# A change to a kernel

A Trainium2 kernel in Tile for eight cores. Each change is traced through the code before it is run; then its result is given, and at the end why.

## The inputs

From the reference program:

~~~python
kernel_name = 'mk_metaformer_d1_conv_nhwc256_r2_303303'
~~~

The reference program's inputs, by name, type and shape, before any split over the cores:

~~~text
x: bfloat16 [1, 64, 128, 128]
L0_conv_ln_w: bfloat16 [64, 128, 128]
L0_conv_ln_b: bfloat16 [64, 128, 128]
L0_conv_wq: bfloat16 [128, 64]
L0_conv_wk: bfloat16 [128, 64]
L0_conv_wv: bfloat16 [128, 64]
L0_conv_wb: bfloat16 [4, 64]
L0_conv_wg_w: bfloat16 [128, 64]
L0_conv_wg_b: bfloat16 [128]
L0_conv_wrep_w: bfloat16 [64, 128]
L0_conv_wrep_b: bfloat16 [64]
L0_ffn_Wg: bfloat16 [128, 8]
L0_ffn_bg: bfloat16 [8]
L0_ffn_W1: bfloat16 [8, 128, 512]
L0_ffn_b1: bfloat16 [8, 512]
L0_ffn_W2: bfloat16 [8, 512, 128]
L0_ffn_b2: bfloat16 [8, 128]
~~~

## The kernel

This version passes the check below.

~~~python
from contextlib import ExitStack
import concourse.bass as bass
import concourse.tile as tile
from concourse import mybir
from concourse.libnrt import PhysicalAddress, get_dma_mask_from_physical, logical_to_physical_core_id
from concourse.masks import make_identity
F32 = mybir.dt.float32
BF16 = mybir.dt.bfloat16
AF = mybir.ActivationFunctionType
ALU = mybir.AluOpType
AX = mybir.AxisListType
GROUPS = [list(range(8))]
NODE = 128
PSUM = bass.MemoryType.PSUM
def input_shard_spec():
    every = ("core_a", "core_b", "hbm")
    return {
        "x": (None, None, every, None),
        "L0_conv_ln_w": (None, every, None),
        "L0_conv_ln_b": (None, every, None),
    }
def kernel(tc, ins, outs):
    nc = tc.nc
    out = outs[0]
    V, S, T, G = nc.vector, nc.scalar, nc.tensor, nc.gpsimd
    def w(name):
        return ins["L0_" + name]
    with ExitStack() as es:
        const = es.enter_context(tc.tile_pool(name="const", bufs=1))
        work = es.enter_context(tc.tile_pool(name="work", bufs=2))
        es1 = es.enter_context(ExitStack())
        ps = {"a": es1.enter_context(tc.tile_pool(name="psA", bufs=3, space=PSUM)),
              "b": es1.enter_context(tc.tile_pool(name="psB", bufs=2, space=PSUM))}
        def bankA(shape, dt, name):
            return ps["a"].tile(shape, dt, name=name, tag="a")
        def bankB(shape, dt, name):
            return ps["b"].tile(shape, dt, name=name, tag="b")
        def bankY(shape, dt, name):
            return ps["y"].tile(shape, dt, name=name, tag="y")
        PE, ACT, DVE = mybir.EngineType.PE, mybir.EngineType.Activation, mybir.EngineType.DVE
        es.enter_context(tc.manual_schedule(engines={PE, ACT, DVE, mybir.EngineType.Pool}))
        ones = const.tile([128, 512], BF16, name="ones")
        V.memset(ones[:], 1.0)
        xs = const.tile([128, 8, 128], BF16, name="xs")
        lw = const.tile([128, 8, 128], BF16, name="lw")
        lb = const.tile([128, 8, 128], BF16, name="lb")
        for dst, src in ((xs, ins["x"][0]), (lw, w("conv_ln_w")), (lb, w("conv_ln_b"))):
            for ih in range(2):
                (nc.sync, nc.scalar)[ih].dma_start(out=dst[64 * ih:64 * ih + 64], in_=src[:, 8 * ih:8 * ih + 8, :])
            if dst is xs:
                S.preload_act_table_set("natural_log_exp_and_others")
        wn = const.tile([128, 4, 2, 64], BF16, name="wn")
        wb_n = const.tile([4, 2, 64], BF16, name="wb_n")
        wrep_n = const.tile([64, 128], BF16, name="wrep_n")
        gbr = const.tile([128, 128], BF16, name="gbr")
        rb16 = const.tile([128, 1], BF16, name="rb16")
        b1n = const.tile([32, 128], BF16, name="b1n")
        b2 = const.tile([8, 128], BF16, name="b2")
        Wg = const.tile([128, 8], BF16, name="Wg")
        bg = const.tile([1, 8], BF16, name="bg")
        W1 = const.tile([128, 8, 512], BF16, name="W1")
        W2 = const.tile([128, 8, 4, 128], BF16, name="W2")
        ident = const.tile([128, 128], BF16, name="ident")
        make_identity(nc, ident[:])
        V.memset(gbr[:], 0.0)
        for n, k in ((2, "wq"), (3, "wk"), (None, "wb"), (0, "wv"), (1, "wg_w")):
            G.dma_start(out=wb_n[:] if n is None else wn[:, n],
                        in_=w("conv_" + k)[:, :].unsqueeze(1).broadcast_to([4 if n is None else 128, 2, 64]))
        for ih in range(2):
            nc.sync.dma_start(out=gbr[64 * ih:64 * ih + 1, :], in_=w("conv_wg_b")[:].unsqueeze(0))
        for ih in range(2):
            nc.sync.dma_start(out=rb16[64 * ih:64 * ih + 64], in_=w("conv_wrep_b")[:].unsqueeze(1))
        nc.sync.dma_start(out=wrep_n[:], in_=w("conv_wrep_w")[:, :])
        nc.sync.dma_start(out=Wg[:], in_=w("ffn_Wg")[:, :])
        nc.sync.dma_start(out=bg[:], in_=w("ffn_bg")[:].unsqueeze(0))
        nc.sync.dma_start(out=b1n[:], in_=w("ffn_b1")[:, :].rearrange("e (c p) -> (e c) p", p=128))
        nc.sync.dma_start(out=b2[:], in_=w("ffn_b2")[:, :])
        onesf = const.tile([128, 128], F32, name="onesf")
        V.memset(onesf[:], 1.0)
        mhalf = const.tile([128, 4], F32, name="mhalf")
        V.memset(mhalf[:], -0.5)
        eps1 = const.tile([128, 1], F32, name="eps1")
        V.memset(eps1[:], 1e-6)
        eps2 = const.tile([128, 1], F32, name="eps2")
        V.memset(eps2[:], 1e-5)
        VT = const.tile([128, 16, 4, 33], BF16, name="VT")
        V.memset(VT[:, :, :, 32:33], 1.0)
        nms = const.tile([128, 8, 32], BF16, name="nms")
        V.memset(nms[:], 0.0)
        nmT = const.tile([128, 2, 128], BF16, name="nmT")
        V.memset(nmT[:], 0.0)
        dum = bankB([128, 512], F32, "dum")
        def busy(n, dst=dum[:], cols=512):
            for _ in range(n):
                T.matmul(dst, lhsT=ones[:, 0:128], rhs=ones[:, 0:cols], start=True, stop=True, skip_group_check=True)
        def stats(src, name):
            n = src.shape[1]
            st = work.tile([128, n, 6], F32, name=name + "st")
            mv = work.tile([128, n, 2], F32, name=name + "mv")
            for il in range(n):
                V.bn_stats(out=st[:, il, :], in_=src[:, il, :])
            for il in range(n):
                V.bn_aggr(out=mv[:, il, :], in_=st[:, il, :])
            return mv
        mv = stats(xs, "c")
        ln = work.tile([128, 8], F32, name="ln")
        ve = work.tile([128, 8], F32, name="ve")
        rs = work.tile([128, 8], F32, name="rs")
        wT = const.tile([128, 4, 128], BF16, name="wT")
        wr = const.tile([128, 4, 128], BF16, name="wr")
        wbT = const.tile([128, 4], BF16, name="wbT")
        S.activation(ln[:], mv[:, :, 1], AF.Ln, bias=eps1[:])
        S.activation(rs[:], ln[:], AF.Exp, scale=-0.5)
        busy(11)
        pT = bankB([128, 2, 128], BF16, "pT")
        for n in range(2):
            T.transpose(pT[:, n, :], wn[:, 2 + n, :, :].rearrange("o t c -> o (t c)"), ident[:])
        busy(3)
        pB = bankA([128, 4], BF16, "pB")
        T.transpose(pB[:], wb_n[:].rearrange("o t c -> o (t c)"), ident[0:4, 0:4])
        S.copy(wbT[:], pB[:])
        S.mul(wT[:, 2], pT[:, 0], float(32 ** -0.5))
        S.copy(wT[:, 3], pT[:, 1])
        y2b = work.tile([128, 8], F32, name="y2b")
        y2s = work.tile([128, 1], F32, name="y2s")
        V.tensor_scalar_add(ve[:], mv[:, :, 1], 1e-6)
        V.reciprocal(ve[:], ve[:])
        V.scalar_tensor_tensor(out=y2b[:], in0=ve[:], scalar=1.0, in1=mv[:, :, 1], op0=ALU.mult, op1=ALU.mult, accum_out=y2s[:])
        pv = bankA([16, 1], F32, "pv")
        T.matmul(pv[:], lhsT=onesf[:, 0:16], rhs=y2s[:], start=True, stop=True)
        vmsg = work.tile([16, 1], F32, name="vmsg")
        vall = work.tile([128, 1], F32, name="vall")
        bmsg = const.tile([16, 512], BF16, name="bmsg")
        Ball = const.tile([128, 512], BF16, name="Ball")
        BTall = const.tile([128, 4, 8, 16], BF16, name="BTall")
        yw = const.tile([128, 8, 128], BF16, name="yw")
        nmr = work.tile([128, 8], F32, name="nmr")
        V.scalar_tensor_tensor(out=nmr[:], in0=mv[:, :, 0], scalar=-1.0, in1=rs[:], op0=ALU.mult, op1=ALU.mult)
        pbt0 = bankA([128, 2, 512], F32, "pbt0")
        def bias_mm(src, at, ic):
            for il in range(4 * ic, 4 * ic + 4):
                for ih in range(2):
                    p = slice(64 * ih, 64 * ih + 64)
                    T.matmul(pbt0[:, ih, at + 4 * il:at + 4 * il + 4], lhsT=src[p, il, :], rhs=wbT[p, :], start=True, stop=True)
        for ic in range(2):
            bias_mm(lb, 32, ic)
        Cb = work.tile([128, 2, 32], F32, name="Cb")
        def yrow(il, eng=V):
            if eng is S:
                S.activation(yw[:, il, :], xs[:, il, :], AF.Identity, scale=rs[:, il:il + 1], bias=nmr[:, il:il + 1])
            else:
                eng.tensor_scalar(out=yw[:, il, :], in0=xs[:, il, :], scalar1=mv[:, il, 0:1],
                                  scalar2=rs[:, il:il + 1], op0=ALU.subtract, op1=ALU.mult)
        yrow(0)
        V.tensor_copy(vmsg[:], pv[:])
        yrow(1)
        yrow(3)
        yrow(2, S)
        S.copy(Cb[:], pbt0[:, :, 32:64])
        yrow(5, S)
        yrow(7, S)
        V.tensor_mul(yw[:, 0:4], yw[:, 0:4], lw[:, 0:4])
        yrow(4)
        yrow(6)
        BT = const.tile([128, 4, 16], BF16, name="BT")
        BT2 = const.tile([128, 4, 4, 4], BF16, name="BT2")
        btmsg = const.tile([128, 4, 16], BF16, name="btmsg")
        rg = const.tile([128, 1], F32, name="rg")
        Q = const.tile([128, 16, 128], BF16, name="Q")
        K = const.tile([128, 16, 128], BF16, name="K")
        th = const.tile([128, 16, 128], BF16, name="th")
        def flat(src, p, ic):
            return src[p, 4 * ic:4 * ic + 4, :].rearrange("p a b -> p (a b)")
        pq_ = {}
        def qkv(k):
            for n in range(2):
                if not k:
                    pq_[n] = bankA([128, 2, 512], F32, "pqk")
                for ih in range(2):
                    p = slice(64 * ih, 64 * ih + 64)
                    T.matmul(pq_[n][:, ih], lhsT=(wT, wr)[k][p, 2 + n, :], rhs=flat((lb, yw)[k], p, 0), start=not k, stop=bool(k))
        def qk_out(c, n, eng):
            eng((Q, K)[n][:, 4 * c:4 * c + 4, :].rearrange("p a b -> p (a b)"), pq_[n][:, c // 2])
        def gmm(dst, ih, ic):
            p = slice(64 * ih, 64 * ih + 64)
            T.matmul(dst, lhsT=ones[p, 0:128], rhs=gbr[p, :].unsqueeze(1).broadcast_to([64, 4, 128]),
                     start=True, stop=False, skip_group_check=True)
        def vgmm(dst, n, ih, ic, a):
            p = slice(64 * ih, 64 * ih + 64)
            T.matmul(dst[:, a, :], lhsT=lb[p, 4 * ic + a, :], rhs=wT[p, n, :], start=(n == 0), stop=False, skip_group_check=True)
            T.matmul(dst[:, a, :], lhsT=yw[p, 4 * ic + a, :], rhs=wr[p, n, :], start=False, stop=(a == 3 or n == 0),
                     skip_group_check=True)
        def values(ih, ic):
            pvv = bankB([128, 4, 128], F32, "pvv")
            for a in range(4):
                vgmm(pvv, 0, ih, ic, a)
            g = 4 * (2 * ih + ic)
            return lambda: S.copy(VT[:, g:g + 4, :, 0:32], pvv[:].rearrange("p a (h c) -> p a h c", h=4))
        def qk1(c, n):
            ih, ic = divmod(c, 2)
            p = slice(64 * ih, 64 * ih + 64)
            pq = bankB([128, 512], F32, "pq")
            T.matmul(pq[:], lhsT=wT[p, 2 + n, :], rhs=flat(lb, p, ic), start=True, stop=False)
            T.matmul(pq[:], lhsT=wr[p, 2 + n, :], rhs=flat(yw, p, ic), start=False, stop=True)
            return lambda: S.copy((Q, K)[n][:, 4 * c:4 * c + 4, :].rearrange("p a b -> p (a b)"), pq[:])
        def gates(ih, ic):
            g = 2 * ih + ic
            pgg = bankB([128, 4, 128], F32, "pgg")
            gmm(pgg[:], ih, ic)
            for a in range(4):
                vgmm(pgg, 1, ih, ic, a)
            def rest():
                S.activation(th[:, 4 * g:4 * g + 4], pgg[:], AF.Tanh, scale=0.5)
                gplus(g)
            return rest
        def gplus(g):
            rows = th[:, 4 * g:4 * g + 4].rearrange("p a c -> p (a c)")
            G.tensor_add(rows, rows, ones[:])
        order = (0, 2, 1, 3)
        s1t, s2t, PTt, ot_, o_ = {}, {}, {}, {}, {}
        def hrow(u, z):
            h = 2 * (u % 2) + z
            return h, slice(32 * h, 32 * h + 32)
        def scores(u1, u2, bias1=True, idle=0):
            todo = []
            if u1 is not None:
                s1t[u1] = bankA([128, 2, 4, 128], F32, "sc")
                todo.append((u1, s1t[u1], Q, K))
                busy(idle, s1t[u1][:, 0].rearrange("p a b -> p (a b)"))
            if u2 is not None:
                s2t[u2] = bankA([128, 2, 4, 128], F32, "sc")
                todo.append((u2, s2t[u2], K, Q))
            for a in range(4):
                for u, t, L, R in todo:
                    for z in range(2):
                        h, hp = hrow(u, z)
                        i = 4 * order[u // 2] + a
                        T.matmul(t[:, z, a, :], lhsT=L[hp, i, :], rhs=R[hp, i, :], start=(a == 0), stop=False,
                                 tile_position=(32 * h, 0), skip_group_check=True)
            if bias1:
                biases(u1, u2)
        def biases(u1, u2):
            for r in range(4):
                for z in range(2):
                    if u1 is not None:
                        h, hp = hrow(u1, z)
                        T.matmul(s1t[u1][:, z, :, 32 * r:32 * r + 32], lhsT=BTall[hp, r].rearrange("p q i -> p (q i)"),
                                 rhs=ident[hp, hp].unsqueeze(1).broadcast_to([32, 4, 32]), start=False, stop=True,
                                 tile_position=(32 * h, 0), skip_group_check=True)
                for z in range(2):
                    if u2 is not None:
                        h, hp = hrow(u2, z)
                        T.matmul(s2t[u2][:, z].rearrange("p a (q r i) -> p a q r i", r=4, i=4)[:, :, :, r, :],
                                 lhsT=Ball[hp, 128 * r:128 * r + 128],
                                 rhs=ident[hp, hp].rearrange("p (q i) -> p q i", i=4).unsqueeze(1).broadcast_to([32, 4, 8, 4]),
                                 start=False, stop=False, tile_position=(32 * h, 0), skip_group_check=True)
        wrepT = const.tile([128, 64], BF16, name="wrepT")
        b1T = const.tile([128, 32], F32, name="b1T")
        wrep_p = const.tile([64, 4, 32], BF16, name="wrep_p")
        with tc.collective(replica_groups=GROUPS, shared_outs=[vall[:], Ball[:], BTall[:]], sems=3) as cc:
            inc = cc.remote_dma_broadcast_einops(vall[:], vmsg[:], remote_sem=cc.sems[0], repeat="R p f -> S (R p) f")
            cc.wait_inc(cc.sems[0], inc, acquire=[vall[:]])
            sel8 = const.tile([128, 8], BF16, name="sel8")
            sel = const.tile([128, 8, 128], BF16, name="sel")
            G.tensor_add(sel8[:], ident[:, 0:8], ident[:, 32:40])
            for t in (64, 96):
                G.tensor_add(sel8[:], sel8[:], ident[:, t:t + 8])
            G.tensor_copy(sel[:], sel8[:].unsqueeze(2).broadcast_to([128, 8, 128]))
            G.tensor_copy(wrep_p[:], wrep_n[:].rearrange("o (c h) -> o h c", h=4))
            if True:
                V.tensor_mul(yw[:, 4:8], yw[:, 4:8], lw[:, 4:8])
                pT2 = bankB([128, 2, 128], BF16, "pT")
                for n in range(2):
                    T.transpose(pT2[:, n, :], wn[:, n, :, :].rearrange("o t c -> o (t c)"), ident[:])
                qkv(0)
                pg = bankB([128, 1], F32, "pg")
                T.matmul(pg[:], lhsT=onesf[:], rhs=vall[:], start=True, stop=True)
                S.activation(rg[:], pg[:], AF.Ln, scale=1.0 / (16 * 8192), bias=eps2[:])
                S.activation(rg[:], rg[:], AF.Exp, scale=-0.5)
                S.mul(wr[:, 2:4], wT[:, 2:4], rg[:])
                for ic in range(2):
                    bias_mm(yw, 0, ic)
                qkv(1)
                S.copy(wT[:, 0:2], pT2[:])
                S.mul(wr[:, 0:2], wT[:, 0:2], rg[:])
                V.scalar_tensor_tensor(out=BT[:].rearrange("p h (t i) -> p t i h", t=2),
                                       in0=pbt0[:, :, 0:32].rearrange("p t (i h) -> p t i h", h=4), scalar=rg[:],
                                       in1=Cb[:].rearrange("p t (i h) -> p t i h", h=4), op0=ALU.mult, op1=ALU.add)
                V.tensor_copy(BT2[:].rearrange("p r h i -> p h r i"), BT[:].rearrange("p h (r i) -> p h r i", i=4))
                pmv = bankB([128, 4, 16], F32, "pmv")
                for r in range(4):
                    for h in range(4):
                        T.matmul(pmv[32 * h:32 * h + 32, r, :], lhsT=ident[:, 32 * r:32 * r + 32], rhs=BT[:, h, :], start=True,
                                 stop=True, tile_position=(0, 32 * h), skip_group_check=True)
                V.tensor_copy(btmsg[:], pmv[:])
                qk_out(0, 0, S.copy)
                qk_out(0, 1, V.tensor_copy)
                inc2 = cc.remote_dma_broadcast_einops(BTall[:], btmsg[:], remote_sem=cc.sems[1], repeat="R p r i -> S p r R i")
                pbm = bankB([16, 4, 128], BF16, "pbm")
                for r in range(4):
                    T.transpose(pbm[:, r, :], BT2[:, r].rearrange("p h i -> p (h i)"), ident[:])
                last_bmsg = V.tensor_copy(bmsg[:], pbm[:].rearrange("p r k -> p (r k)"))
                inc = cc.remote_dma_broadcast_einops(Ball[:], bmsg[:], remote_sem=cc.sems[2], repeat="R (h i) f -> S (h R i) f",
                                                     sizes={"h": 4})
                qk_out(2, 0, S.copy)
                qk_out(2, 1, S.copy)
                S.preload_act_table_set("exp_and_others")
                scores(0, None, bias1=False, idle=2)
            cc.wait_inc(cc.sems[1], inc2, acquire=[BTall[:]])
            cc.wait_inc(cc.sems[2], inc, acquire=[Ball[:]])
        for e in range(0, 8, 2):
            for dst, src in ((W1, w("ffn_W1")[e:e + 2].rearrange("e d h -> d e h")),
                             (W2, w("ffn_W2")[e:e + 2].rearrange("e (c p) d -> p e c d", p=128))):
                d = nc.sync.dma_start(out=dst[:, e:e + 2], in_=src)
                tc.add_manual_dep(d.ins, last_bmsg.ins.name,
                                  mybir.DependencyInfo(mybir.DependencyClass.Sync, mybir.DependencyReason.DATA), reason="queue")
        rb = const.tile([128, 1], F32, name="rb")
        G.tensor_copy(rb[:], rb16[:])
        bg4 = const.tile([1, 4, 8], BF16, name="bg4")
        G.tensor_copy(bg4[:], bg[:].unsqueeze(1).broadcast_to([1, 4, 8]))
        t_all = const.tile([128, 8, 128], F32, name="t_all")
        tnT = const.tile([128, 8, 128], BF16, name="tnT")
        wd = const.tile([128, 8, 8], F32, name="wd")
        def mx(u):
            V.tensor_reduce(out=nms[:, u, 0:8].rearrange("p (z i) -> p z i", z=2), in_=s1t[u][:], axis=AX.X, op=ALU.max, negate=True)
        def neg(u):
            for q in range(4):
                p = slice(32 * q, 32 * q + 32)
                V.transpose(out=nmT[p, u % 2, p], in_=nms[p, u, :])
        def ex(u):
            for z in range(2):
                for a in range(4):
                    T.matmul(s2t[u][:, z, a, :], lhsT=sel[:, 4 * z + a, :], rhs=nmT[:, u % 2], start=False, stop=True,
                             skip_group_check=True)
            PTt[u] = work.tile([128, 2, 4, 128], BF16, name="PT")
            S.activation(PTt[u][:], s2t[u][:], AF.Exp)
        def pvmm(u):
            g = order[u // 2]
            po = bankB([128, 4, 2, 33], F32, "po")
            for a in range(4):
                for z in range(2):
                    T.matmul(po[:, a, z, :], lhsT=PTt[u][:, z, a, :], rhs=VT[:, 4 * g + a, hrow(u, z)[0], :], start=True, stop=True)
            return po
        def rzs(u, po):
            rz = work.tile([128, 4, 2], F32, name="rz")
            V.reciprocal(rz[:], po[:, :, :, 32])
            return rz
        def pvout(u, po, rz):
            g = order[u // 2]
            o1 = work.tile([128, 4, 2, 32], BF16, name="o1")
            V.tensor_tensor(out=o1[:], in0=po[:, :, :, 0:32], in1=rz[:].unsqueeze(3).broadcast_to([128, 4, 2, 32]), op=ALU.mult)
            if u % 2 == 0:
                o_[g] = work.tile([128, 4, 4, 32], BF16, name="o", bufs=3)
            hs = slice(2 * (u % 2), 2 * (u % 2) + 2)
            G.tensor_tensor(out=o_[g][:, :, hs, :], in0=o1[:],
                            in1=th[:, 4 * g:4 * g + 4, :].rearrange("p a (h c) -> p a h c", h=4)[:, :, hs, :], op=ALU.mult)
        def otr(*gs, eng=S.copy, bank=bankB):
            pt = bank([128, len(gs), 4, 128], BF16, "pt")
            ot = work.tile([128, len(gs), 4, 128], BF16, name=f"ot{len(gs)}")
            for n, g in enumerate(gs):
                for a in range(4):
                    T.transpose(pt[:, n, a, :], o_[g][:, a].rearrange("p h c -> p (h c)"), ident[:])
                ot_[g] = ot[:, n]
            return lambda: eng(ot[:], pt[:])
        def wrep(ic, bank=bankB, idle=0):
            pr = bank([128, 4, 128], F32, "pr")
            busy(idle, pr[:])
            for ih in range(2):
                T.matmul(pr[64 * ih:64 * ih + 64], lhsT=wrepT[:], rhs=ot_[2 * ih + ic], start=True, stop=True,
                         tile_position=(0, 64 * ih))
            V.scalar_tensor_tensor(out=t_all[:, 4 * ic:4 * ic + 4, :], in0=pr[:], scalar=rb[:],
                                   in1=xs[:, 4 * ic:4 * ic + 4, :], op0=ALU.add, op1=ALU.add)
        def rstd(mv):
            y = work.tile([128, 4], F32, name="ny")
            v = work.tile([128, 4], F32, name="nv")
            G.tensor_scalar_add(v[:], mv[:, :, 1], 1e-5)
            G.tensor_tensor(out=y[:], in0=v[:], in1=mhalf[:], op=ALU.pow)
            return y
        def norm(ic, mv, rs, act=()):
            tn = work.tile([128, 4, 128], BF16, name="tn")
            if act:
                nm = work.tile([128, 4], F32, name="nm")
                V.scalar_tensor_tensor(out=nm[:], in0=mv[:, :, 0], scalar=-1.0, in1=rs[:], op0=ALU.mult, op1=ALU.mult)
            for il in range(4):
                src = t_all[:, 4 * ic + il, :]
                if il in act:
                    S.activation(tn[:, il, :], src, AF.Identity, scale=rs[:, il:il + 1], bias=nm[:, il:il + 1])
                else:
                    V.tensor_scalar(out=tn[:, il, :], in0=src, scalar1=mv[:, il, 0:1], scalar2=rs[:, il:il + 1],
                                    op0=ALU.subtract, op1=ALU.mult)
            return tn
        def tokens(ic, tn, eng, pt=None):
            pt = pt or bankB([128, 4, 128], BF16, "ptn")
            for il in range(4):
                T.transpose(pt[:, il, :], tn[:, il, :], ident[:])
            eng(tnT[:, 4 * ic:4 * ic + 4], pt[:])
        def gate(ic):
            sl = slice(4 * ic, 4 * ic + 4)
            pl = bankB([128, 4, 8], F32, "pl")
            T.matmul(pl[:], lhsT=ones[0:1, 0:128], rhs=bg4[:], start=True, stop=False, skip_group_check=True)
            for il in range(4):
                T.matmul(pl[:, il, :], lhsT=tnT[:, 4 * ic + il, :], rhs=Wg[:], start=False, stop=(il == 3), skip_group_check=True)
            lg = work.tile([128, 4, 8], F32, name="lg")
            V.tensor_copy(lg[:], pl[:])
            mx8 = work.tile([128, 4, 8], F32, name="mx8")
            for il in range(4):
                V.max(out=mx8[:, il, :], in_=lg[:, il, :])
            ms = work.tile([128, 4], F32, name="ms")
            V.tensor_add(ms[:], mx8[:, :, 0], mx8[:, :, 1])
            dl = work.tile([128, 4, 8], F32, name="dl")
            V.scalar_tensor_tensor(out=dl[:], in0=ms[:].unsqueeze(2).broadcast_to([128, 4, 8]), scalar=-0.5, in1=lg[:],
                                   op0=ALU.mult, op1=ALU.add)
            mk = work.tile([128, 4, 8], F32, name="mk")
            V.tensor_tensor(out=mk[:], in0=lg[:], in1=mx8[:, :, 1:2].broadcast_to([128, 4, 8]), op=ALU.is_ge)
            V.tensor_scalar_mul(mk[:], mk[:], 0.5)
            def rest():
                S.activation(dl[:], dl[:], AF.Tanh)
                V.scalar_tensor_tensor(out=wd[:, sl], in0=dl[:], scalar=1.0, in1=mk[:], op0=ALU.add, op1=ALU.mult)
                wdb = work.tile([128, 4, 8], BF16, name="wdb")
                G.tensor_copy(wdb[:], wd[:, sl])
                return wdb
            return rest
        def wdt(wdb):
            pw = bankB([8, 4, 128], BF16, "pw")
            for il in range(4):
                T.transpose(pw[:, il, :], wdb[:, il, :], ident[:])
            wdT = work.tile([8, 4, 128], BF16, name="wdT")
            V.tensor_copy(wdT[:], pw[:])
            return wdT
        def addb2(ic, wdT):
            tsl = t_all[:, 4 * ic:4 * ic + 4, :]
            p2 = bankB([128, 4, 128], F32, "p2")
            for il in range(4):
                T.matmul(p2[:, il, :], lhsT=wdT[:, il, :], rhs=b2[:], start=True, stop=True)
            V.tensor_add(tsl, tsl, p2[:])
        res = const.tile([128, 8, 128], BF16, name="res")
        left = [8] * 8
        class Unit:
            def __init__(self, e, lo, n):
                self.e, self.lo, self.n, self.hs, self.py, self.hold = e, lo, n, [], None, False
            def add(self):
                for r in range(4):
                    b = self.lo + r
                    left[b] -= 1
                    V.scalar_tensor_tensor(out=t_all[:, b, :], in0=self.py[:, r, :], scalar=wd[:, b, self.e:self.e + 1],
                                           in1=t_all[:, b, :], op0=ALU.mult, op1=ALU.add)
            def up(self, c, idle=0):
                e, lo, n = self.e, self.lo, self.n
                ph = bankA([128, n, 128], F32, "ph")
                busy(idle, ph[:])
                for q in range(0, n, 4):
                    m = min(4, n - q)
                    T.matmul(ph[:, q:q + m], lhsT=W1[:, e, 128 * c:128 * c + 128], rhs=tnT[:, lo + q:lo + q + m],
                             start=True, stop=True)
                hh = work.tile([128, n, 128], BF16, name="hh", bufs=10)
                S.activation(hh[:], ph[:], AF.Gelu, bias=b1T[:, 4 * e + c:4 * e + c + 1])
                self.hs.append(hh)
            def down_all(self):
                e, lo, n = self.e, self.lo, self.n
                py = bankY([128, n, 128], F32, "py")
                for k in range(4):
                    for q in range(n):
                        T.matmul(py[:, q, :], lhsT=self.hs[k][:, q, :], rhs=W2[:, e, k, :], start=(k == 0 and q == 0),
                                 stop=(k == 3), skip_group_check=True)
                for q in range(n):
                    left[lo + q] -= 1
                    V.scalar_tensor_tensor(out=res[:, lo + q, :], in0=py[:, q, :], scalar=wd[:, lo + q, e:e + 1],
                                           in1=t_all[:, lo + q, :], op0=ALU.mult, op1=ALU.add)
            def down(self, c):
                e, n = self.e, self.n
                for q in range(n * c // 4, n * (c + 1) // 4):
                    if q % 4 == 0:
                        self.py = bankY([128, min(4, n - q), 128], F32, "py")
                    for k in range(4):
                        T.matmul(self.py[:, q % 4, :], lhsT=self.hs[k][:, q, :], rhs=W2[:, e, k, :], start=(k == 0), stop=(k == 3))
                    if q % 4 == 3 or q == n - 1:
                        if self.hold:
                            continue
                        for r in range(q - q % 4, q + 1):
                            b = self.lo + r
                            left[b] -= 1
                            V.scalar_tensor_tensor(out=(t_all if left[b] else res)[:, b, :], in0=self.py[:, r % 4, :],
                                                   scalar=wd[:, b, e:e + 1], in1=t_all[:, b, :], op0=ALU.mult, op1=ALU.add)
        pieces = ((0, 4), (4, 2), (6, 2))
        evs = [const.tile([128, 8, n * 128], BF16, name=f"every{lo}") for lo, n in pieces]
        def phys(logical, node):
            return logical_to_physical_core_id(logical, node, trn_type="TRN2")
        same = all(phys(c, 0) == phys(c, 1) for c in range(NODE))
        def arms(engine):
            for arm in tc.SwitchCoreId([engine], n=NODE if same else 4 * NODE):
                rank = arm.logical % 8
                node = arm.node_id_4 & 1
                cores = [phys((arm.logical - rank + r) % NODE, node) for r in range(8)]
                yield rank, PhysicalAddress.from_phys(cores[0]), [get_dma_mask_from_physical(c, cores[0]) for c in cores]
        def send(cc, *ks):
            for rank, to, masks in arms(mybir.EngineType.Pool):
                for k in ks:
                    lo, n = pieces[k]
                    cc.remote_dma(evs[k][:, rank, :], res[:, lo:lo + n].rearrange("p a b -> p (a b)"), remote_sem=cc.sems[k],
                                  pid=to.pnc, routing_id=to.rid, dma_engine_mask=masks[rank])
                for k in ks if rank == 0 else ():
                    cc.wait_inc(cc.sems[k], sum(bin(m).count("1") for m in masks), acquire=[evs[k][:]])
        def write(cc, *ks):
            for rank, _, masks in arms(mybir.EngineType.SP):
                for k in ks if rank == 0 else ():
                    lo, n = pieces[k]
                    for ih in range(2):
                        dst = out[0].rearrange("c (r h i) j -> h c r i j", r=8, h=2)[ih][:, :, lo:lo + n, :]
                        nc.sync.dma_start(out=dst, in_=evs[k][64 * ih:64 * ih + 64].rearrange("p r (i j) -> p r i j", i=n))
        with tc.collective(replica_groups=GROUPS, shared_outs=[e[:] for e in evs], sems=3) as cc:
            if True:
                biases(0, None)
                mx(0)
                neg(0)
                scores(1, 0)
                values(0, 0)()
                def small():
                    pWb = bankB([128, 96], BF16, "pWb")
                    T.transpose(pWb[:, 0:64], wrep_p[:].rearrange("o h c -> o (h c)"), ident[0:64, 0:64])
                    T.transpose(pWb[:, 64:96], b1n[:], ident[0:32, 0:32])
                    def rest():
                        S.mul(wrepT[:], pWb[:, 0:64], 0.5)
                        S.copy(b1T[:], pWb[:, 64:96])
                    return rest
                later = ((lambda: gates(0, 0), lambda: gates(1, 0)), (lambda: values(1, 0), lambda: qk1(1, 0)), (lambda: qk1(1, 1), lambda: gates(0, 1)),
                         (lambda: values(0, 1), lambda: qk1(3, 0)), (lambda: qk1(3, 1), lambda: otr(0), small),
                         (lambda: otr(2), lambda: gates(1, 1)), (lambda: values(1, 1),), ())
                for u in range(8):
                    if u:
                        scores(u + 1 if u < 7 else None, u)
                    ex(u)
                    if u:
                        po = pvmm(u - 1)
                    if u < 7:
                        mx(u + 1)
                    if u == 6:
                        wrep(0, bankA)
                    if u and u < 6:
                        rz = rzs(u - 1, po)
                    if u == 6:
                        mv0 = stats(t_all[:, 0:4, :], "t")
                        rs0 = rstd(mv0)
                    if u < 7:
                        neg(u + 1)
                    if u == 7:
                        tn0 = norm(0, mv0, rs0)
                    if u > 5:
                        rz = rzs(u - 1, po)
                    if u:
                        pvout(u - 1, po, rz)
                    for f in later[u]:
                        f()()
                    if u == 6:
                        keep = bankA([128, 512], F32, "keep")
                        busy(5, keep[:])
                busy(4, keep[:])
                S.preload_act_table_set("gelu_and_others")
                po = pvmm(7)
                ptn = bankA([128, 4, 128], BF16, "ptn")
                tokens(0, tn0, V.tensor_copy, ptn)
                otr(1)()
                pvout(7, po, rzs(7, po))
                es1.close()
                ps.update({t: es.enter_context(tc.tile_pool(name="ps" + n, bufs=2, space=PSUM))
                           for t, n in (("a", "H"), ("b", "M"), ("y", "Y"))})
                units = [Unit(e, 0, 4) for e in range(3)] + [Unit(e, 0, 8) for e in range(3, 8)]
                units += [Unit(e, 4, 4) for e in range(2)] + [Unit(2, 4, 2), Unit(2, 6, 2)]
                last = units[-1]
                units[0].hold = True
                for k, u in enumerate(units):
                    for c in range(4):
                        u.up(c)
                        if k:
                            units[k - 1].down(c)
                        if (k, c) == (0, 1):
                            keep = bankB([128, 512], F32, "keep")
                            busy(1, keep[:])
                            ot3 = otr(3, eng=V.tensor_copy)
                            ot3()
                        if (k, c) == (0, 3):
                            wrep(1)
                            mv1 = stats(t_all[:, 4:8, :], "t")
                            rs1 = rstd(mv1)
                            rest = gate(0)
                        if (k, c) == (1, 2):
                            tn1 = norm(1, mv1, rs1)
                        if (k, c) == (1, 3):
                            wdb = rest()
                        if (k, c) == (4, 1):
                            wdT = wdt(wdb)
                        if (k, c) == (2, 2):
                            tokens(1, tn1, V.tensor_copy)
                            units[0].add()
                        if (k, c) == (4, 3):
                            addb2(0, wdT)
                        if (k, c) == (3, 0):
                            rest = gate(1)
                        if (k, c) == (3, 3):
                            wdb1 = rest()
                        if (k, c) == (9, 0):
                            wdT = wdt(wdb1)
                        if (k, c) == (9, 2):
                            addb2(1, wdT)
                    if u is units[-4]:
                        send(cc, 0)
                        write(cc, 0)
                send(cc, 1)
                last.down_all()
                send(cc, 2)
                write(cc, 1, 2)
~~~

## The check

Each version is built for the chip and then run in the instruction-level simulator with its race detector on. The run must end, and the outputs must be finite and agree with the reference within bounds. A version can fail by a data race, a semaphore race, a deadlock, NaN or inf, wrong values, a read of memory that it has not written, or a refusal by the build. The simulator fills memory that was never written with NaN and refuses most reads of bytes that still belong to an earlier tile. Tile gives a tile its slot at its first write; tiles of one tag take their slots in the order in which the code first writes them, while other ready work may be reordered; a deadlock over slots is found when the kernel is built.

## Change 1, to the kernel above

~~~diff
--- before.py
+++ after.py
@@ -512,8 +512,10 @@
                 biases(0, None)
                 mx(0)
                 neg(0)
-                scores(1, 0)
+                scores(1, 0, bias1=False)
                 values(0, 0)()
+                gates(0, 0)()
+                biases(1, 0)
                 def small():
                     pWb = bankB([128, 96], BF16, "pWb")
                     T.transpose(pWb[:, 0:64], wrep_p[:].rearrange("o h c -> o (h c)"), ident[0:64, 0:64])
@@ -522,12 +524,16 @@
                         S.mul(wrepT[:], pWb[:, 0:64], 0.5)
                         S.copy(b1T[:], pWb[:, 64:96])
                     return rest
-                later = ((lambda: gates(0, 0), lambda: gates(1, 0)), (lambda: values(1, 0), lambda: qk1(1, 0)), (lambda: qk1(1, 1), lambda: gates(0, 1)),
-                         (lambda: values(0, 1), lambda: qk1(3, 0)), (lambda: qk1(3, 1), lambda: otr(0), small),
-                         (lambda: otr(2), lambda: gates(1, 1)), (lambda: values(1, 1),), ())
+                def no():
+                    return lambda: None
+                pre = (no, lambda: qk1(1, 0), lambda: gates(1, 0), lambda: qk1(3, 1), lambda: values(0, 1), lambda: otr(2),
+                       lambda: values(1, 1), no)
+                post = (lambda: values(1, 0), lambda: qk1(1, 1), lambda: qk1(3, 0), lambda: gates(0, 1), lambda: otr(0),
+                        lambda: gates(1, 1), small, no)
                 for u in range(8):
                     if u:
                         scores(u + 1 if u < 7 else None, u)
+                    pre[u]()()
                     ex(u)
                     if u:
                         po = pvmm(u - 1)
@@ -548,8 +554,7 @@
                         rz = rzs(u - 1, po)
                     if u:
                         pvout(u - 1, po, rz)
-                    for f in later[u]:
-                        f()()
+                    post[u]()()
                     if u == 6:
                         keep = bankA([128, 512], F32, "keep")
                         busy(5, keep[:])
~~~

### Trace

1. Hunks.
 - Hunk 1: `scores(1, 0)` loses its bias part. After `values(0, 0)()` come `gates(0, 0)()` and then `biases(1, 0)`. It touches PSUM tags "a" (s1t[1], s2t[0]) and "b" (pvv, pgg), and `th` rows 0 to 3.
 - Hunk 2: `later` is replaced by `no`, `pre` and `post`, and `pre[u]()()` is inserted before `ex(u)`. Tag "b" tiles, `VT`, `Q`, `K`, `th`, `ot_`, `wrepT` and `b1T` move in time.
 - Hunk 3: the loop over `later[u]` becomes `post[u]()()`. No semaphore, shape or tag is new.

2. Hunk 1, accumulation. Does delaying the biases break the groups in s1t[1] and s2t[0]? `scores` opens each z with `start=(a == 0)`. Each z slice is `[4, 128]` F32, 2 KiB, one whole bank. The Trainium skill's PSUM page says that the start flag clears the written-bits of the whole bank over the quadrants written. At a=0 the bits clear once; a=1..3 overwrite fresh columns; the biases then add with `start=False`. Between them only `values` and `gates` run on PE, both in `bankB` tiles, which are other banks. `biases(1, 0)` still precedes `ex(0)`, which adds the `sel` matmuls, and `mx(1)`, which reads s1t[1]. The group is intact.

3. Hunk 1, operands of `gates(0, 0)`. It reads `gbr`, `lb`, `yw`, `wT[:, 1]` and `wr[:, 1]`. `S.copy(wT[:, 0:2], pT2[:])` and `S.mul(wr[:, 0:2], ...)` stand in the first collective block, earlier. Tanh here uses the set loaded by `S.preload_act_table_set("exp_and_others")`, also earlier, and the skill's ScalarE page lists tanh in that set. `gplus` writes `th` on Pool from SBUF operands. Nothing is missing here.

4. Tag "b" has two slots. Can the new order wait on itself? Each `f()()` allocates one tile, fills it and evacuates it on the spot. `po` is allocated by `pvmm(u - 1)` after `pre[u]` has been evacuated. It is read by `rzs` and `pvout` before `post[u]` allocates. Trip u=3: `pre` qk1(3,1) takes a slot and `S.copy` frees it; `po` takes the other; `post` gates(0,1) takes the next. At most one older tile is still awaiting its evacuation, whose inputs are already issued. No cycle forms.

5. The dictionary of pieces is checked against their readers, with `order = (0, 2, 1, 3)`, so that u=0,1 is g=0; 2,3 is g=2; 4,5 is g=1; 6,7 is g=3.
 - Q and K: `scores(4, 3)` at u=3 needs c=1, written by qk1(1,0) and qk1(1,1) in trip 1. `scores(6, 5)` at u=5 needs c=3, written by qk1(3,0) in post[2] and qk1(3,1) in pre[3]. The c=2 rows come from `qk_out(2, ...)`.
 - VT: `pvmm(0)` at u=1 needs values(0,0), before the loop. `pvmm(2)` at u=3 needs values(1,0), post[0]. `pvmm(4)` at u=5 needs values(0,1), pre[4]. `pvmm(6)` at u=7 needs values(1,1), pre[6].
 - th: `pvout(0)` at u=1 needs gates(0,0), before the loop. `pvout(2)` at u=3 needs gates(1,0), pre[2]. `pvout(4)` at u=5 needs gates(0,1), post[3]. `pvout(6)` at u=7 needs gates(1,1), post[5].
 Every one of these is written ahead of its reader.

6. Transposes of `o_`. otr(0) in post[4] reads `o_[0]`, finished by `pvout(1)` at u=2. otr(2) in pre[5] reads `o_[2]`, finished by `pvout(3)` at u=4. The "o" tag has `bufs=3`; `o_[3]` is the fourth tile, first written at u=7, after otr(0) released the first. `ot1` has two slots: `ot_[0]` and `ot_[2]` are both live until `wrep(0)` at u=6, and otr(1) writes the third only after the loop. That holds.

7. `small`: who writes `wrepT` before its first read? The only writer is `S.mul(wrepT[:], pWb[:, 0:64], 0.5)` in the `rest` of `small`. In the old table `small` stood in `later[4]`, trip 4. In the new `post` the entries by index are 0 values(1,0), 1 qk1(1,1), 2 qk1(3,0), 3 gates(0,1), 4 otr(0), 5 gates(1,1), 6 `small`, 7 `no`. So `small` runs at the end of trip 6.

8. The reader: within trip 6 the code runs `scores(7, 6)`, `pre[6]` values(1,1), `ex(6)`, `pvmm(5)`, `mx(7)`, then `if u == 6: wrep(0, bankA)`. `wrep` issues `T.matmul(pr[64 * ih:64 * ih + 64], lhsT=wrepT[:], rhs=ot_[2 * ih + ic], ...)` for ih=0 and 1. Only afterwards come `stats`, `rstd`, `neg(7)`, `rzs`, `pvout(5)` and `post[6]`. Is there an earlier writer of `wrepT`? Its creation, `wrepT = const.tile([128, 64], BF16, name="wrepT")`, writes nothing, and `wrep_p` is a different tile, written by Pool. None exists.

9. Could scheduling pull the write ahead of the read? `tc.manual_schedule(engines={PE, ACT, DVE, Pool})` names PE and ACT, so their code order is kept. Moreover a read traced before the write can depend only on earlier writes; the later `S.mul` gets an ordering after the read instead. So the two matmuls of `wrep(0)` load stationary weights from bytes that nothing has written, on every schedule. The const pool's tile does not even have a slot at that moment, since a tile gets one at its first write.

10. The remaining consumers: `b1T` is first read by `up` in the unit loop, after trip 6, so it stays safe. `wrep(1)` at (0, 3) also comes after `small`. `busy(5, keep[:])` follows post[6] and uses a tag "a" tile, unaffected.

11. Weighing. The reordering of values, gates and qk1 is consistent, and the split bias is sound. The one certain fault is `wrep(0)` reading `wrepT` before `small` fills it. If the read went through, NaN would spread into `t_all[:, 0:4]`; but the unwritten read itself is met first, either where the tile is used without a slot or where the simulator sees it. The forecast is a read of never-written memory.

Verdict before the run: it reads memory that it has not written, or goes out of bounds (chance of passing: 3 in 100).

### Result

The version read memory that it had not written, or went out of bounds.

~~~text
concourse.bass_interp.WorkerFailure: Worker process crashed during simulation: 1 (exit code 1), 2 (exit code 1), 3 (exit code 1), 4 (exit code 1), 5 (exit code 1), 6 (exit code 1), 7 (exit code 1), 8 (exit code 1)
Worker 1 raised RuntimeError: Attempt to read data for sbuf tensor wrepT_265 (id: 54) accessed memory that's uninitialized
(The other workers' errors are in this exception's `raised`, and on stderr.)
~~~

## Trying a fix

Steps 7 and 8 found this fault: the message's `wrepT_265` is the tile `wrepT`, read by `wrep(0, bankA)` before `post[6]` runs `small`. `small` must move ahead; swapping it with `gates(1, 1)` keeps one piece per slot, and that gate is needed only by `pvout(6)`.

~~~diff
--- before.py
+++ after.py
@@ -530,5 +530,5 @@
                        lambda: values(1, 1), no)
                 post = (lambda: values(1, 0), lambda: qk1(1, 1), lambda: qk1(3, 0), lambda: gates(0, 1), lambda: otr(0),
-                        lambda: gates(1, 1), small, no)
+                        small, lambda: gates(1, 1), no)
                 for u in range(8):
                     if u:
~~~

`small` now fills `wrepT` at the end of trip 5, before `wrep(0)` in trip 6. `gates(1, 1)` moves to the end of trip 6, and its `th` rows are read first by `pvout(6)` in trip 7. Each piece still evacuates its tag "b" tile at once, after `po` has been read, and the Tanh precedes the Gelu table preload. A second fault hidden by the early stop remains possible, but the other readers check out. Chance of passing: 93 in 100.

The patched version passed the check.

The run confirms that `wrepT` is filled before `wrep(0)` and that no second fault stops this order; the patched version was not run on a chip. The patch cures the fault and gives up only the earlier place of `gates(1, 1)`. The try's "needed only by `pvout(6)`" is false: `pvout(7)` reads the same `th` rows, later still. By the code, the empty entry `pre[0]` could also hold `small`; that was not run.

## Why change 1 failed

The deciding rule is write before first read, from the code and the message: Tile derives dependencies from code order, so it cannot make a read wait for a write that comes later in the code. Before the change, `small` stood in `later[4]`, two trips ahead of `wrep(0)`. A chip would be harmed (not run): the matmuls would use leftover SBUF bytes and corrupt `t_all[:, 0:4]`.

The trace in hindsight. Steps 7 and 8 decided it, and both hold. Step 11 left open whether the tile would fail for want of a slot or in the simulator; the message settles that the build got through and the simulator refused the read. The patched version keeps the split biases and the new order of the values, gates and qk1 pieces, except that `gates(1, 1)` moves from `post[5]` to `post[6]`.

To carry over. When pieces of work move within a loop trip or to another trip, list for each piece every tile it writes and find the first reader in code order, in whichever trip it stands, including readers guarded by a fixed trip number; the write must come before it in the code.
